# A change to a kernel

A Trainium2 kernel in raw Bass for eight cores. Each change is traced through the code before it is run; then its result is given, and at the end why.

## The inputs

The reference program's inputs, by name, type and shape, before any split over the cores:

~~~text
x: float32 [32, 56, 128]
ctx_768: float32 [32, 1500, 96]
g_xattn: float32 [1]
g_ffn: float32 [1]
L0_xattn_Wq: float32 [128, 128]
L0_xattn_bq: float32 [128]
L0_xattn_Wk: float32 [96, 128]
L0_xattn_bk: float32 [128]
L0_xattn_Wv: float32 [96, 128]
L0_xattn_bv: float32 [128]
L0_xattn_Wo: float32 [128, 128]
L0_xattn_bo: float32 [128]
L0_ffn_Wg: float32 [128, 8]
L0_ffn_bg: float32 [8]
L0_ffn_W1: float32 [8, 128, 512]
L0_ffn_b1: float32 [8, 512]
L0_ffn_W2: float32 [8, 512, 128]
L0_ffn_b2: float32 [8, 128]
~~~

## The kernel

This version passes the check below. Parts that the changes do not touch are left out, as marked.

~~~python
from contextlib import ExitStack
import numpy as np
import concourse.bass as bass
from concourse import mybir
F32 = mybir.dt.float32
F32R = mybir.dt.float32r
ALU = mybir.AluOpType
ACT = mybir.ActivationFunctionType
AX_X = mybir.AxisListType.X
NCORES = 8
P = 128
BATCHES, NQ, D = 32, 56, 128
NK, KD = 1500, 96
HEADS = 16
NE, HID = 8, 512
B = BATCHES // NCORES
TILES = 2
TP = B * NQ // TILES
TOK = B * NQ
HD = D // HEADS
QUADS = 4
QH = HEADS // QUADS
QR = QH * HD
SL = HID // P
NU = NE * SL
KEY_COLS = {"wk": D, "ident": P}
QUERY_COLS = {"wq": D, "bq": 1, "head_mask": HEADS, "quad_mask": QH, "wv": D}
LATER_COLS = {"gate_in": 2, "bo": D, "wo": D, "wg": NE, "bg": NE, "b1": NU, "b2": D, "lower": NE * NE}
def columns(table):
    at, found = 0, {}
    for name, width in table.items():
        found[name] = (at, at + width)
        at += width
    return found, at
KEY_AT, KEY_W = columns(KEY_COLS)
QUERY_AT, QUERY_W = columns(QUERY_COLS)
LATER_AT, LATER_W = columns(LATER_COLS)
def gated_xattn_moe(nc, x, ctxT_in, key_in, query_in, later_in, W1, W2, out):
    CR = KD + 1
    SCALE = float(HD) ** -0.5
    LN_EPS, GATE_EPS = 1e-5, 1e-12
    EULER = float(np.e)
    KT = 12
    KP = NK // KT
    GT = 4
    NG = KT // GT
    CK = GT * KP
    HQ = HEADS * NQ
    HALF = HQ // 2
    QN = QH * NQ
    SR = 3 * QR
    KS = SR + 1
    MT = HQ // P
    MN = MT * NG
    MH = -(-HALF // P)
    PAIRS = HEADS // 2
    PQ = 2 * NQ
    VW = 32
    RB = 32
    VC = 2 * HD + 1
    J, R = 4, 2
    TOP = 2
    SLOTS = 5
    STEPS = 2 * KT
    GROUP = 6
    LAG = 2 * SLOTS
    SB, MB = 3, 3
    EARLY = 7
    SECOND_MAX = [(m, m + 1, g) for g in range(NG) for m in range(MH, MT)]
    MAX_JOBS = [[(m, m + 2, g) for g in range(NG) for m in range(0, MH, 2)] + SECOND_MAX]
    MAX_JOBS += [[(m, m + 1, g) for g in range(NG) for m in range(MH)] + SECOND_MAX] * (B - 1)
    FRONT = [("value", 0, 0), ("max", 0, 0), ("key", 0, 1), ("max", 0, 1), ("query", 1), ("max", 0, 2), ("key", 0, 2),
             ("max", 0, 3), ("value", 0, 1), ("max", 0, 4), ("select",), ("max", 0, 5), ("value", 0, 2),
             ("key", 1, 0), ("row", 0, 0), ("key", 1, 1)]
    KEYS_BY_ACT = 2
    FRONT_BANKS = {("key", 0, 0): "pv", ("value", 0, 0): "second", ("key", 0, 1): "pv", ("key", 0, 2): "second",
                   ("value", 0, 1): "pv", ("key", 1, 0): "first", ("key", 1, 1): "pv"}
    WARM, WARM_COLS = 6, 192
    WORK = [
# ... lines 80 to 87 left out
    GW = SL * TP
    GATE_STEPS = 16
    FIRST_PAIRS = len(MAX_JOBS[0]) - len(SECOND_MAX)
    assert KT * KP == NK and MT * P == HQ and TILES * TP == TOK and TP == 2 * NQ
    with ExitStack() as stack:
        def sb(name, shape, dt=F32):
            return stack.enter_context(nc.sbuf_tensor(name, shape, dt))
        def psum(name, shape):
            return stack.enter_context(nc.psum_tensor(name, shape, F32))
        def sem(name):
            return stack.enter_context(nc.semaphore(name))
# ... lines 99 to 104 left out
        later = sb("later", [P, LATER_W])
        def part_of(packed, table, name):
            return packed[:, table[name][0]:table[name][1]]
        wk_rows, ident = part_of(key_w, KEY_AT, "wk")[0:CR], part_of(key_w, KEY_AT, "ident")
        wq, bq_c, head_mask, quad_mask, wv = (part_of(query_w, QUERY_AT, n) for n in QUERY_COLS)
        wv_rows = wv[0:CR]
        gate_in, bo_b, wo, wg, bg_b, b1_cols, b2_rows, lower = (
            part_of(later, LATER_AT, n) for n in LATER_COLS)
        gate_tanh = sb("gate_tanh", [P, 2])
        bo_gated = sb("bo_gated", [TP, D])
        minus_half = sb("minus_half", [TP, TILES])
        euler = sb("euler", [TP, NE])
        zero = sb("zero", [P, 1])
        x_nat = sb("x_nat", [TP, TILES, D])
        xn = sb("xn", [TP, TILES, D])
        xnT = sb("xnT", [P, TOK])
        stats = [sb(f"stats{n}", [TP, TILES, 6]) for n in range(2)]
        mean_var = [sb(f"mean_var{n}", [TP, TILES, 2]) for n in range(2)]
        var_eps = [sb(f"var_eps{n}", [TP, TILES]) for n in range(2)]
        rstd = [sb(f"rstd{n}", [TP, TILES]) for n in range(2)]
        q_full = sb("q_full", [P, TOK])
        q_round = sb("q_round", [P, TOK], F32R)
        q_low = sb("q_low", [P, TOK], F32R)
        q_mix_all = sb("q_mix", [P, QUADS, TOK])
        q_mix = q_mix_all[0:3 * QR]
        q_h = [sb(f"q_h{k}", [P, HEADS, NQ], F32R) for k in range(2)]
        q_quad = [sb(f"q_quad{k}", [P, QUADS, QN], F32R) for k in range(2)]
        ctx_gelu = sb("ctx_gelu", [P, NE * GW])
        ctxT = [ctx_gelu[0:CR, k * NK:(k + 1) * NK].rearrange("c (t p) -> c t p", p=KP) for k in range(2)]
        ctx_h = sb("ctx_h", [CR, 2, CK], F32R)
        ctx_l = sb("ctx_l", [CR, 2, CK], F32R)
        wk_h = sb("wk_h", [CR, D], F32R)
        wk_l = sb("wk_l", [CR, D], F32R)
        key_h = [sb(f"key_h{k}", [P, KT, KP], F32R) for k in range(2)]
        key_l = [sb(f"key_l{k}", [P, KT, KP], F32R) for k in range(2)]
        keys = sb("keys", [P, 2, QUADS, KT, KP], F32R)
        select = key_l[1][:].rearrange("p t k -> p (t k)")[:, 0:5 * QUADS * QR].rearrange(
            "p (g k r) -> p g k r", g=QUADS, k=5)
        part_max = sb("part_max", [P, MT, NG])
        key_full = sb("key_full", [P, NG, CK])
        neg_max = sb("neg_max", [P, MT, RB])
        max_rows = sb("max_rows", [P, MT, RB])
        val_gelu = sb("val_gelu", [P, NE * GW])
        val_all = val_gelu[:, 0:2 * KT * PAIRS * VC].rearrange("p (k t a d) -> p k t a d", k=2, t=KT, a=PAIRS)
        val = [val_all[0:KP, k] for k in range(2)]
        prob_all = sb("prob_all", [P, SLOTS, HQ])
        prob = [prob_all[0:KP, k] for k in range(SLOTS)]
        warm = prob_all[:, 0, 0:512]
        acc = sb("acc", [P, R, 2, TP])
        den_inv = sb("den_inv", [TP, HEADS])
        heads = sb("heads", [TP, D])
        headsT = sb("headsT", [P, TP])
        x_bo = sb("x_bo", [TP, TILES, D])
        x1 = sb("x1", [TP, TILES, D])
        xn2 = sb("xn2", [TP, D])
        x2T = sb("x2T", [P, TOK])
        w1 = sb("w1", [P, NE, HID])
        w2 = sb("w2", [P, NE, HID])
        gelu = [ctx_gelu[:].rearrange("p (e q) -> p e q", e=NE),
                val_gelu[:].rearrange("p (e q) -> p e q", e=NE)]
        gatesT = sb("gatesT", [P, TOK])
        x_out = sb("x_out", [TP, TILES, D])
        logit = sb("logit", [TP, NE])
        lexp = sb("lexp", [TP, NE])
        gates_all = sb("gates_all", [TP, TILES, P])
        rank = sb("rank", [TP, NE])
        lmax = sb("lmax", [TP, 1])
        lsum = sb("lsum", [TP, 1])
        cmp_gt = sb("cmp_gt", [TP, NE, NE])
        cmp_eq = sb("cmp_eq", [TP, NE, NE])
        table_warm = sb("table_warm", [P, 1])
        x_loaded = sem("x_loaded")
        key_w_loaded = sem("key_w_loaded")
        query_w_loaded = sem("query_w_loaded")
        wv_loaded = sem("wv_loaded")
        later_loaded = sem("later_loaded")
        ctx_loaded = [sem(f"ctx_loaded{k}") for k in range(2)]
        ctx_part = [sem(f"ctx_part{g}") for g in range(NG)]
        ctx_ones_loaded = sem("ctx_ones_loaded")
        w1_loaded = sem("w1_loaded")
        w2_loaded = sem("w2_loaded")
        k_copied = [[sem(f"k{k}_half{n}_copied") for n in range(2)] for k in range(2)]
        k_part_copied = [sem(f"k_part{g}_copied") for g in range(NG)]
        out_stored = sem("out_stored")
        consts_ready = sem("consts_ready")
        first_ones_ready = sem("first_ones_ready")
        ones_copied = sem("ones_copied")
        val_ones_ready = sem("val_ones_ready")
        neg_zeros_ready = sem("neg_zeros_ready")
        warm_ready = sem("warm_ready")
        select_zeros_ready = sem("select_zeros_ready")
        select_ready = sem("select_ready")
        tanh_ready = sem("tanh_ready")
        bo_ready = sem("bo_ready")
        ln_stats = [sem(f"ln{n}_stats") for n in (1, 2)]
        ln_var = [sem(f"ln{n}_var") for n in (1, 2)]
        ln_eps = [sem(f"ln{n}_eps") for n in (1, 2)]
        ln_rstd = [sem(f"ln{n}_rstd") for n in (1, 2)]
        ln_done = [sem(f"ln{n}_done") for n in (1, 2)]
        xn_transposed = sem("xn_transposed")
        xnT_copied = sem("xnT_copied")
        q_projected = sem("q_projected")
        q_copied = [sem(f"q_tile{t}_copied") for t in range(TILES)]
        q_selected = sem("q_selected")
        q_mix_copied = sem("q_mix_copied")
        q_rounded = sem("q_rounded")
        q_split = sem("q_split")
        first_heads_ready = sem("first_heads_ready")
        q_h_ready = sem("q_h_ready")
        q_quad_ready = sem("q_quad_ready")
        wk_h_ready = sem("wk_h_ready")
        wk_l_ready = sem("wk_l_ready")
        ctx_h_ready = sem("ctx_h_ready")
        ctx_l_ready = sem("ctx_l_ready")
        k_projected = sem("k_projected")
        first_h_ready = sem("first_h_ready")
        k_full_ready = sem("k_full_ready")
        k_h_ready = sem("k_h_ready")
        k_l_ready = sem("k_l_ready")
        max_scored = sem("max_scored")
        max_reduced = sem("max_reduced")
        neg_max_ready = sem("neg_max_ready")
        max_transposed = sem("max_transposed")
        rows_placed = sem("rows_placed")
        val_done = sem("val_done")
        val_copied = sem("val_copied")
        scored = sem("scored")
        exp_done = sem("exp_done")
        pv_done = sem("pv_done")
        acc_copied = sem("acc_copied")
        acc_transposed = sem("acc_transposed")
        den_ready = sem("den_ready")
        heads_ready = sem("heads_ready")
        heads_transposed = sem("heads_transposed")
        headsT_copied = sem("headsT_copied")
        projected = sem("projected")
        x_bo_ready = sem("x_bo_ready")
        x1_ready = sem("x1_ready")
        x2_transposed = sem("x2_transposed")
        x2T_ready = sem("x2T_ready")
        logits_done = sem("logits_done")
        gate_step = sem("gate_step")
        gate_exp = sem("gate_exp")
        gates_transposed = sem("gates_transposed")
        gates_copied = sem("gates_copied")
        biases_done = sem("biases_done")
        biases_added = sem("biases_added")
        hidden_done = sem("hidden_done")
        hidden_kept = sem("hidden_kept")
        gelu_done = sem("gelu_done")
        multiplied = sem("multiplied")
        summed = sem("summed")
        units = [(b, t, n) for b in range(B) for n in range(2) for t in range(KT)]
        def units_of(b):
            return STEPS * (b + 1)
        kinds = {
            "m": [("max", b, i) for b in range(B) for i in range(len(MAX_JOBS[b]))][FIRST_PAIRS:],
            "r": [("row", b, n) for b in range(B) for n in range(2)][1:],
            "k": [("key", b, g) for b in range(B) for g in range(NG)][NG + 2:],
# ... lines 264 to 266 left out
            "c": [("round", b, g) for b in range(2, B) for g in range(NG)],
            "g": [("gate", i) for i in range(3, GATE_STEPS, 3)],
            "a": [("acc",)], "d": [("heads",)], "p": [("project",)], "y": [("apply",)], "t": [("tokens",)],
            "l": [("logits",)], "s": [("gates",)], "b": [("biases",)]}
        taken = {letter: iter(jobs) for letter, jobs in kinds.items()}
        steps = {(b, step): [next(taken[letter]) for letter in WORK[b][step]]
                 for b in range(B) for step in range(STEPS)}
        def jobs_after(u):
            return steps[units[u][0], u % STEPS]
        order = [("key", 0, 0)] + FRONT
        for u in range(len(units)):
            order += jobs_after(u)
        max_order = [job[1:] for job in order if job[0] == "max"]
        assert all(order.count(job) == 1 for jobs in kinds.values() for job in jobs)
        late = list(range(EARLY, NE))
        def rows_of(b):
            return 2 * (b + 1)
        def read_of(job):
            if job[0] == "key":
                return k_full_ready, NG * job[1] + job[2] + 1
            if job[0] == "value":
                return val_copied, NG * job[1] + job[2] + 1
            return {"acc": (heads_ready, 1), "heads": (headsT_copied, 1), "project": (x1_ready, 1),
                    "tokens": (x2T_ready, 1), "logits": (gate_step, 1), "gates": (gates_copied, 1),
                    "biases": (biases_added, 1)}[job[0]]
        def max_size(b, i):
            return MAX_JOBS[b][i][1] - MAX_JOBS[b][i][0]
        def maxes_before(b):
            return sum(len(jobs) for jobs in MAX_JOBS[:b])
        max_at = {job: k for k, job in enumerate(max_order)}
        max_slot, max_free = {}, {}
        reader, singles = {}, 0
        for job, k in max_at.items():
            if max_size(*job) == 2:
                max_slot[job] = SB - 1 + 2 * (k % 2)
            else:
                max_slot[job] = SB + singles % MB
                singles += 1
            used = range(max_slot[job], max_slot[job] + max_size(*job))
            max_free[job] = max(reader.get(slot, 0) for slot in used)
            for slot in used:
                reader[slot] = k + 1
        bank_wait = {}
        bank_read = {"misc": (q_copied[1], 1), "pv": None, "first": (q_mix_copied, 1), "second": None}
        for job in order:
            if job[0] not in ("max", "row", "query", "select", "weigh", "hidden", "round", "apply", "gate"):
                bank = FRONT_BANKS.get(job, "misc")
                bank_wait[job] = bank_read[bank]
                bank_read[bank] = read_of(job)
        def bank_of(job):
            return {"misc": misc_ps, "pv": pv_ps, "first": scores_ps[:, 0], "second": scores_ps[:, 1]}[FRONT_BANKS.get(job, "misc")]
        def x_bank(t):
            return misc_ps[:, t * TP:(t + 1) * TP]
        def query_bank(t):
            return scores_ps[:, 0, 0:TP] if t == 0 else misc_ps[:, TOK:TOK + TP]
        def max_banks(b, i):
            return work_ps[:, max_slot[b, i]:max_slot[b, i] + max_size(b, i), 0:CK]
        def row_block(n, k):
            return max_rows[RB * k:RB * k + 1, slice(*((0, MH), (MH, MT))[n])]
        def row_place(b, n, k):
            return q_quad[b % 2][SR:KS].rearrange("p g n -> p (g n)").rearrange("p (m k c) -> p m k c", k=P // RB, c=RB)[
                :, slice(*((0, MH), (MH, MT))[n]), k]
        def keys_copied(b, n):
            return k_copied[b % 2][n], 16 * 3 * (QUADS // 2) * (b // 2 + (n == 1 or b % 2 == 1))
        def prob_of(u):
            return prob[u // 2 % SLOTS][:, u % 2 * HALF:(u % 2 + 1) * HALF]
        def second_bank(k):
            return work_ps[0:TP, (2, 5, 3, 4)[k] if k < 4 else 5 - k % 2, 0:D]
        def hidden_bank(t, e):
            return max_ps[:, e % MB] if t == 0 else work_ps[:, e % 4]
        block = stack.enter_context(nc.Block())
        @block.sync
        def _(sp):
            def load_ctx(b):
                if b == 3:
                    sp.wait_ge(k_projected, NG * 2)
                    sp.wait_ge(val_done, NG * 2)
                sp.dma_start(ctxT[b % 2][0:KD], ctxT_in[b][0:KD].rearrange("c (t p) -> c t p", p=KP)
                             ).then_inc(ctx_loaded[b % 2], 16)
            def load_ctx_ones(k):
                sp.dma_start(ctxT[k][KD:CR], ctxT_in[k][KD:CR].rearrange("c (t p) -> c t p", p=KP)
                             ).then_inc(ctx_ones_loaded, 16)
            def copy_key_rows(b, g, tiles, copied):
                for n, part in enumerate((key_h[b % 2], key_l[b % 2], key_h[b % 2])):
                    sp.dma_start(keys[n * QR:(n + 1) * QR, b % 2, g, tiles].bitcast(F32),
                                 part[g * QR:(g + 1) * QR, tiles].bitcast(F32)).then_inc(copied, 16)
            def copy_keys(b):
                sp.wait_ge(k_l_ready, NG * (b + 1))
                for g in range(QUADS):
                    if b >= 2 and g % 2 == 0:
                        sp.wait_ge(scored, STEPS * (b - 2) + KT * (g // 2 + 1))
                    copy_key_rows(b, g, slice(0, KT), k_copied[b % 2][g // 2])
            def load_weights(src, dst, quarter, loaded):
                experts = slice(2 * quarter, 2 * quarter + 2)
                sp.dma_start(dst[:, experts], src[:, experts]).then_inc(loaded, 16)
            sp.dma_start(x_nat[:], x).then_inc(x_loaded, 16)
            for g in range(NG):
                sp.dma_start(ctxT[0][0:KD, GT * g:GT * g + GT],
                             ctxT_in[0][0:KD, g * CK:(g + 1) * CK].rearrange("c (t p) -> c t p", p=KP)
                             ).then_inc(ctx_part[g], 16)
                if g == 0:
                    for k in range(2):
                        load_ctx_ones(k)
            sp.dma_start(later[:], later_in).then_inc(later_loaded, 16)
            load_ctx(1)
            sp.wait_ge(first_ones_ready, 2)
            for k, first in ((0, 2), (1, 0), (1, 2)):
                sp.dma_start(keys[SR:KS, k, first:first + 2].bitcast(F32), keys[SR:KS, 0, 0:2].bitcast(F32)
                             ).then_inc(ones_copied, 16)
            for g in range(NG):
                sp.wait_ge(k_l_ready, g + 1)
                for quad in range(QUADS // 2):
                    copy_key_rows(0, quad, slice(GT * g, GT * g + GT), k_part_copied[g])
            for quad in range(QUADS // 2, QUADS):
                copy_key_rows(0, quad, slice(0, KT), k_copied[0][1])
            copy_keys(1)
            load_ctx(3)
            copy_keys(2)
            for n in range(4):
                load_weights(W1, w1, n, w1_loaded)
            copy_keys(3)
            for n in range(4):
                load_weights(W2, w2, n, w2_loaded)
            for t in range(TILES):
                sp.wait_ge(summed, NE * (t + 1))
                sp.dma_start(out[:, t], x_out[:, t]).then_inc(out_stored, 16)
            sp.wait_ge(out_stored, 16 * TILES)
        @block.gpsimd
        def _(pool):
            def root(n, t):
                pool.wait_ge(ln_eps[n], t + 1)
                nc.gpsimd.tensor_tensor(out=rstd[n][:, t:t + 1], in0=var_eps[n][:, t:t + 1], in1=minus_half[:, t:t + 1],
                                        op=ALU.pow).then_inc(ln_rstd[n], 1)
            def spread_heads(b, n):
                tokens = slice(b * NQ, (b + 1) * NQ)
                heads8 = slice(n * HEADS // 2, (n + 1) * HEADS // 2)
                if b >= 2:
                    pool.wait_ge(max_reduced, maxes_before(b - 1))
                nc.gpsimd.tensor_tensor(
                    out=q_h[b % 2][:, heads8, :],
                    in0=q_full[:, tokens].rearrange("p (a q) -> p a q", a=1).to_broadcast([P, HEADS // 2, NQ]),
                    in1=head_mask[:, heads8].rearrange("p (h a) -> p h a", a=1).to_broadcast([P, HEADS // 2, NQ]),
                    op=ALU.mult).then_inc(q_h_ready, 1)
            def spread_quads(b):
                tokens = slice(b * NQ, (b + 1) * NQ)
                if b >= 2:
                    pool.wait_ge(scored, units_of(b - 2))
                else:
                    pool.wait_ge(q_mix_copied, QUADS // 2)
                for g in range(QUADS):
                    half = nc.gpsimd.tensor_tensor(
                        out=q_quad[b % 2][0:3 * QR, g].rearrange("p (h q) -> p h q", q=NQ),
                        in0=q_mix[:, g:g + 1, tokens].to_broadcast([3 * QR, QH, NQ]),
                        in1=quad_mask[0:3 * QR].rearrange("p (h a) -> p h a", a=1).to_broadcast([3 * QR, QH, NQ]),
                        op=ALU.mult)
                    if g % 2:
                        half.then_inc(q_quad_ready, 1)
            def gate_exponentials(t):
                pool.wait_ge(gate_step, GATE_STEPS * t + 3)
                nc.gpsimd.tensor_tensor(out=lexp[:], in0=euler[:], in1=logit[:], op=ALU.pow).then_inc(gate_exp, 1)
            def value_ones(k):
                nc.gpsimd.memset(val[k][:, :, :, HD * 2:VC], 1.0).then_inc(val_ones_ready, 1)
            def split_high(b, g):
                i = NG * b + g
                pool.wait_ge(k_full_ready, i + 1)
                if b >= 2 and g == 0:
                    for n in range(b == 2, 2):
                        pool.wait_ge(*keys_copied(b - 2, n))
                    for part_copied in k_part_copied:
                        pool.wait_ge(part_copied, 16 * 3 * QUADS // 2)
                    pool.wait_ge(max_reduced, maxes_before(b - 1))
                nc.gpsimd.tensor_tensor(out=key_h[b % 2][:, GT * g:GT * g + GT].rearrange("c t p -> c (t p)"),
                                        in0=key_full[:, i % NG], in1=zero[:].to_broadcast([P, CK]), op=ALU.add
                                        ).then_inc(k_h_ready, 1)
            def split_low(b, g):
                i = NG * b + g
                tiles = slice(GT * g, GT * g + GT)
                if b < KEYS_BY_ACT:
                    pool.wait_ge(first_h_ready, i + 1)
                    pool.wait_ge(k_full_ready, i + 1)
                else:
                    pool.wait_ge(k_h_ready, i - NG * KEYS_BY_ACT + 1)
                nc.gpsimd.tensor_tensor(out=key_l[b % 2][:, tiles].rearrange("c t p -> c (t p)"),
                                        in0=key_full[:, i % NG],
                                        in1=key_h[b % 2][:, tiles].rearrange("c t p -> c (t p)").bitcast(F32),
                                        op=ALU.subtract).then_inc(k_l_ready, 1)
            def ctx_low(b, g):
                i = NG * (b - 2) + g
                pool.wait_ge(ctx_h_ready, i + 1)
                if i >= 2:
                    pool.wait_ge(k_projected, 2 * NG + i - 1)
                nc.gpsimd.tensor_tensor(out=ctx_l[:, i % 2],
                                        in0=ctxT[b % 2][:, GT * g:GT * g + GT].rearrange("c t p -> c (t p)"),
                                        in1=ctx_h[:, i % 2].bitcast(F32), op=ALU.subtract).then_inc(ctx_l_ready, 1)
            nc.gpsimd.memset(warm, 0.0).then_inc(warm_ready, 1)
            nc.gpsimd.memset(minus_half[:], -0.5).then_inc(consts_ready, 1)
            nc.gpsimd.memset(euler[:], EULER).then_inc(consts_ready, 1)
            nc.gpsimd.memset(zero[:], 0.0).then_inc(consts_ready, 1)
            nc.gpsimd.memset(gates_all[:], 0.0).then_inc(consts_ready, 1)
            nc.gpsimd.memset(select.bitcast(F32), 0.0).then_inc(select_zeros_ready, 1)
            nc.gpsimd.memset(neg_max[:], 0.0).then_inc(neg_zeros_ready, 1)
            pool.wait_ge(consts_ready, 4)
            root(0, 0)
            pool.wait_ge(ln_done[0], 1)
            root(0, 1)
            pool.wait_ge(query_w_loaded, 16)
            pool.wait_ge(q_copied[0], 1)
            spread_heads(0, 1)
            split_low(0, 0)
            split_low(0, 1)
            pool.wait_ge(q_rounded, 1)
            nc.gpsimd.tensor_tensor(out=q_low[:], in0=q_full[:], in1=q_round[:].bitcast(F32), op=ALU.subtract
                                    ).then_inc(q_split, 1)
            split_low(0, 2)
            value_ones(0)
            value_ones(1)
            spread_quads(0)
            spread_heads(1, 0)
            for g in range(2):
                split_low(1, g)
            spread_heads(1, 1)
            split_low(1, 2)
            nc.gpsimd.tensor_tensor(out=wk_h[:], in0=wk_rows, in1=zero[0:CR].to_broadcast([CR, D]), op=ALU.add
                                    ).then_inc(wk_h_ready, 1)
            pool.wait_ge(wk_h_ready, 1)
            nc.gpsimd.tensor_tensor(out=wk_l[:], in0=wk_rows, in1=wk_h[:].bitcast(F32), op=ALU.subtract
                                    ).then_inc(wk_l_ready, 1)
            ctx_low(2, 0)
            spread_quads(1)
            ctx_low(2, 1)
            for n in range(2):
                spread_heads(2, n)
            split_high(2, 0)
            split_low(2, 0)
            ctx_low(2, 2)
            for g in range(1, NG):
                split_high(2, g)
                split_low(2, g)
            spread_quads(2)
            ctx_low(3, 0)
            ctx_low(3, 1)
            for n in range(2):
                spread_heads(3, n)
            split_high(3, 0)
            split_low(3, 0)
            ctx_low(3, 2)
            for g in range(1, NG):
                split_high(3, g)
                split_low(3, g)
            pool.wait_ge(bo_ready, 1)
            nc.gpsimd.tensor_tensor(out=x_bo[:], in0=x_nat[:],
                                    in1=bo_gated[:].rearrange("p (a d) -> p a d", a=1).to_broadcast([TP, TILES, D]),
                                    op=ALU.add).then_inc(x_bo_ready, 1)
            spread_quads(3)
            for t in range(TILES):
                root(1, t)
                gate_exponentials(t)
        @block.scalar
        def _(act):
            act.dma_start(key_w[:], key_in).then_inc(key_w_loaded, 16)
            first, end = QUERY_AT["wv"]
            act.dma_start(query_w[:, 0:first], query_in[:, 0:first]).then_inc(query_w_loaded, 16)
            act.dma_start(query_w[:, first:end], query_in[:, first:end]).then_inc(wv_loaded, 16)
            def key_job(b, g):
                i = NG * b + g
                bank = bank_of(("key", b, g))
                act.wait_ge(k_projected, i + 1)
                if b < KEYS_BY_ACT:
                    nc.scalar.activation(key_h[b][:, GT * g:GT * g + GT],
                                         bank[:, 0:CK].rearrange("c (t p) -> c t p", p=KP),
                                         ACT.Copy).then_inc(first_h_ready, 1)
                    if i == 0:
                        copy_xnT(1)
                if b >= 1:
                    act.wait_ge(k_l_ready, i - NG + 1)
                nc.scalar.activation(key_full[:, i % NG], bank[:, 0:CK], ACT.Copy).then_inc(k_full_ready, 1)
            def copy_xnT(t):
                act.wait_ge(xn_transposed, t + 1)
                nc.scalar.activation(xnT[:, t * TP:(t + 1) * TP], x_bank(t), ACT.Copy
                                     ).then_inc(xnT_copied, 1)
            def row_job(b, n):
                act.wait_ge(max_transposed, 2 * b + n + 1)
                if b >= 2:
                    act.wait_ge(scored, units_of(b - 2))
                for k in range(P // RB):
                    last = nc.scalar.activation(row_place(b, n, k), row_block(n, k), ACT.Copy)
                last.then_inc(rows_placed, 1)
            def round_ctx(b, g):
                i = NG * (b - 2) + g
                act.wait_ge(ctx_loaded[b % 2], 16 * ((b + 1) // 2))
                if i >= 2:
                    act.wait_ge(k_projected, 2 * NG + i - 1)
                nc.scalar.activation(ctx_h[:, i % 2], ctxT[b % 2][:, GT * g:GT * g + GT].rearrange("c t p -> c (t p)"),
                                     ACT.Copy).then_inc(ctx_h_ready, 1)
            def value_job(b, g):
                act.wait_ge(val_done, NG * b + g + 1)
                nc.scalar.activation(val[b % 2][:, GT * g:GT * g + GT, :, 0:2 * HD],
                                     bank_of(("value", b, g))[0:KP].rearrange("k (t p d) -> k t p d", t=GT, d=2 * HD),
                                     ACT.Copy).then_inc(val_copied, 1)
            def finish_acc(b):
                act.wait_ge(pv_done, units_of(b))
                if b == 2:
                    act.wait_ge(acc_transposed, 1)
                half = slice((b % 2) * NQ, (b % 2 + 1) * NQ)
                nc.scalar.activation(acc[:].rearrange("p r a q -> p (r a) q")[:, :, half],
                                     pv_ps[:, 0:R * PQ].rearrange("p (n q) -> p n q", q=NQ),
                                     ACT.Copy).then_inc(acc_copied, 1)
            def do(job):
                if job[0] == "key":
                    key_job(*job[1:])
                elif job[0] == "value":
                    value_job(*job[1:])
                elif job[0] == "row" and job[1] >= 1:
                    row_job(*job[1:])
                elif job[0] == "round":
                    round_ctx(*job[1:])
                elif job[0] == "weigh" and GROUP * (job[1] + 1) % STEPS == 0:
                    finish_acc(GROUP * (job[1] + 1) // STEPS - 1)
            act.wait_ge(key_w_loaded, 16)
            act.wait_ge(select_zeros_ready, 1)
            ident_quads = ident.rearrange("p (g a r) -> p g a r", g=QUADS, a=1)
            nc.scalar.activation(select[:, :, 0:2], ident_quads.to_broadcast([P, QUADS, 2, QR]), ACT.Copy)
# ... lines 589 to 591 left out
            for job in FRONT:
# ... lines 593 to 606 left out
                if job == ("value", 0, NG - 1):
                    act.wait_ge(k_projected, NG)
                    act.dma_start(ctxT[0][0:KD], ctxT_in[2][0:KD].rearrange("c (t p) -> c t p", p=KP)
                                  ).then_inc(ctx_loaded[0], 16)
            for u, (b, t, n) in enumerate(units):
                step = u % STEPS
                act.wait_ge(scored, u + 1)
                if u >= LAG:
                    act.wait_ge(pv_done, u - LAG + 1)
                nc.scalar.activation(prob_of(u), scores_ps[0:KP, u % SB, 0:HALF], ACT.Exp, scale=SCALE
                                     ).then_inc(exp_done, 1)
                if u == 1:
# ... lines 619 to 623 left out
            def gelu_pair(n):
                act.wait_ge(hidden_kept, 2 * n + 2)
                nc.scalar.activation(gelu[0][:, 2 * n:2 * n + 2], gelu[0][:, 2 * n:2 * n + 2], ACT.Gelu
                                     ).then_inc(gelu_done, 1)
            def gelu_second(e):
                if e % 2:
                    act.wait_ge(hidden_kept, NE + e // 2 + 1)
                    nc.scalar.activation(gelu[1][:, e], gelu[1][:, e], ACT.Gelu).then_inc(gelu_done, 1)
                else:
                    act.wait_ge(hidden_done, NE + e + 1)
                    for sl in range(SL):
                        units = slice(sl * TP, (sl + 1) * TP)
                        ins = nc.scalar.activation(gelu[1][:, e, units], hidden_bank(1, e)[:, units],
                                                   ACT.Gelu, bias=b1_cols[:, SL * e + sl:SL * e + sl + 1])
                    ins.then_inc(gelu_done, 1)
# ... lines 639 to 643 left out
        def _(dve):
            def norm_stats(n, t, src):
                nc.vector.bn_stats(stats[n][:, t], src).then_inc(ln_stats[n], 1)
                dve.wait_ge(ln_stats[n], t + 1)
                nc.vector.bn_aggr(mean_var[n][:, t], stats[n][:, t]).then_inc(ln_var[n], 1)
                dve.wait_ge(ln_var[n], t + 1)
                nc.vector.tensor_scalar(var_eps[n][:, t:t + 1], mean_var[n][:, t, 1:2], LN_EPS, None, ALU.add
                                        ).then_inc(ln_eps[n], 1)
            def norm_apply(n, t, dst, src):
                dve.wait_ge(ln_rstd[n], t + 1)
                nc.vector.tensor_scalar(dst, src, mean_var[n][:, t, 0:1], rstd[n][:, t:t + 1],
                                        ALU.subtract, ALU.mult).then_inc(ln_done[n], 1)
            def max_job(b, i):
                m0, m1, g = MAX_JOBS[b][i]
                first = len(MAX_JOBS[b]) - len(SECOND_MAX)
                if b >= 1 and i in (0, first):
                    dve.wait_ge(neg_max_ready, 2 * b - (i == 0))
                dve.wait_ge(max_scored, max_at[b, i] + 1)
                nc.vector.reduce_max(part_max[:, m0:m1, g], max_banks(b, i), AX_X).then_inc(max_reduced, 1)
                if i in (first - 1, len(MAX_JOBS[b]) - 1):
                    negate_max(b, int(i >= first))
            def negate_max(b, n):
# ... lines 666 to 669 left out
                else:
                    dve.wait_ge(neg_zeros_ready, 1)
                nc.vector.tensor_reduce(neg_max[:, first:end, 0], part_max[:, first:end], AX_X, ALU.max, negate=True
                                        ).then_inc(neg_max_ready, 1)
# ... lines 674 to 678 left out
            def place_row(n):
                dve.wait_ge(max_transposed, n + 1)
                for k in range(P // RB):
                    last = nc.vector.reduce_max(row_place(0, n, k),
                                                row_block(n, k).rearrange("p m (c a) -> p m c a", a=1), AX_X)
                last.then_inc(rows_placed, 1)
            def finish_acc():
                dve.wait_ge(pv_done, len(units))
                half = slice((B - 1) % 2 * NQ, ((B - 1) % 2 + 1) * NQ)
                nc.vector.tensor_copy(acc[:].rearrange("p r a q -> p (r a) q")[:, :, half],
                                      pv_ps[:, 0:R * PQ].rearrange("p (n q) -> p n q", q=NQ)).then_inc(acc_copied, 1)
            def denominators(t):
                dve.wait_ge(acc_transposed, t + 1)
                nc.vector.reciprocal(den_inv[:].rearrange("q (n a) -> q n a", a=1),
                                     misc_ps[0:TP, :].rearrange("q (n w) -> q n w", w=VW)[:, :, 2 * HD:2 * HD + 1]
                                     ).then_inc(den_ready, 1)
            def normalise(t):
                v = misc_ps[0:TP, :].rearrange("q (r a j w) -> q r a j w", r=R, a=2, j=J)
                dve.wait_ge(den_ready, t + 1)
                for a in range(2):
                    ins = nc.vector.tensor_tensor(
                        heads[:].rearrange("q (r j a d) -> q r a j d", r=R, j=J, a=2)[:, :, a],
                        v[:, :, a, :, HD * a:HD * a + HD],
                        den_inv[:].rearrange("q (r a j w) -> q r a j w", r=R, a=2, w=1)[:, :, a]
                        .to_broadcast([TP, R, J, HD]), ALU.mult)
                ins.then_inc(heads_ready, 1)
            def copy_headsT(t):
                dve.wait_ge(heads_transposed, t + 1)
                nc.vector.tensor_copy(headsT[:], misc_ps[:, 0:TP]).then_inc(headsT_copied, 1)
            def residual(t):
                dve.wait_ge(projected, t + 1)
                dve.wait_ge(x_bo_ready, 1)
                nc.vector.scalar_tensor_tensor(out=x1[:, t], in0=misc_ps[0:TP, 0:D], scalar=gate_tanh[0:TP, 0:1],
                                               in1=x_bo[:, t], op0=ALU.mult, op1=ALU.add).then_inc(x1_ready, 1)
                dve.wait_ge(x1_ready, t + 1)
                norm_stats(1, t, x1[:, t])
            def copy_tokens(t):
                dve.wait_ge(x2_transposed, t + 1)
                nc.vector.tensor_copy(x2T[:, t * TP:(t + 1) * TP], misc_ps[:, 0:TP]).then_inc(x2T_ready, 1)
# ... lines 718 to 764 left out
            def copy_gates(t):
                dve.wait_ge(gates_transposed, t + 1)
                nc.vector.tensor_copy(gatesT[:, t * TP:(t + 1) * TP], misc_ps[:, 0:TP]).then_inc(gates_copied, 1)
            def add_biases(t):
                dve.wait_ge(biases_done, t + 1)
                nc.vector.tensor_tensor(x_out[:, t], misc_ps[0:TP, 0:D], x1[:, t], ALU.add).then_inc(biases_added, 1)
            def add_expert(k):
                t, e = k // NE, k % NE
                dve.wait_ge(multiplied, k + 1)
                if e == 0:
                    dve.wait_ge(biases_added, t + 1)
                else:
                    dve.wait_ge(summed, k)
                nc.vector.scalar_tensor_tensor(out=x_out[:, t], in0=second_bank(k),
                                               scalar=gates_all[:, t, e:e + 1], in1=x_out[:, t],
                                               op0=ALU.mult, op1=ALU.add).then_inc(summed, 1)
            def keep_hidden(t, e):
                dve.wait_ge(hidden_done, NE * t + e + 1)
                bank = hidden_bank(t, e)
                nc.vector.tensor_tensor(gelu[t][:, e].rearrange("p (s q) -> p s q", s=SL),
                                        bank[:, 0:GW].rearrange("p (s q) -> p s q", s=SL),
                                        b1_cols[:, SL * e:SL * e + SL].rearrange("p (s a) -> p s a", a=1)
                                        .to_broadcast([P, SL, TP]), ALU.add).then_inc(hidden_kept, 1)
            def scale_bias():
                dve.wait_ge(tanh_ready, 1)
                nc.vector.tensor_scalar(bo_gated[:], bo_b[0:TP], gate_tanh[0:TP, 0:1], None, ALU.mult
                                        ).then_inc(bo_ready, 1)
# ... lines 792 to 808 left out
                    copy_tokens(0)
                elif job[0] == "logits":
                    for i in range(3):
                        gate(0, i)
                elif job[0] == "gate":
                    for i in range(job[1], min(GATE_STEPS, job[1] + 3)):
                        gate(0, i)
                elif job[0] == "gates":
                    copy_gates(0)
                elif job[0] == "biases":
                    add_biases(0)
            for g in range(2):
                nc.vector.memset(keys[SR:KS, 0, g].bitcast(F32), 1.0).then_inc(first_ones_ready, 1)
            dve.wait_ge(x_loaded, 16)
            for t in range(TILES):
                norm_stats(0, t, x_nat[:, t])
            for t in range(TILES):
                norm_apply(0, t, xn[:, t], x_nat[:, t])
            dve.wait_ge(q_projected, 1)
            nc.vector.tensor_scalar(q_full[:, 0:TP], query_bank(0), bq_c, None, ALU.add
                                    ).then_inc(q_copied[0], 1)
            dve.wait_ge(q_copied[0], 1)
            heads8 = slice(0, HEADS // 2)
            nc.vector.tensor_tensor(
                q_h[0][:, heads8, :],
                q_full[:, 0:NQ].rearrange("p (a q) -> p a q", a=1).to_broadcast([P, HEADS // 2, NQ]),
                head_mask[:, heads8].rearrange("p (h a) -> p h a", a=1).to_broadcast([P, HEADS // 2, NQ]),
                ALU.mult).then_inc(first_heads_ready, 1)
            for job in FRONT:
                do(job)
            for u, (b, t, n) in enumerate(units):
                for job in jobs_after(u):
                    do(job)
                    if job == ("row", 0, 1):
                        scale_bias()
            for e in late[:-2]:
                keep_hidden(0, e)
            finish_acc()
            for e in late[-2:-1]:
                keep_hidden(0, e)
            denominators(1)
            normalise(1)
            keep_hidden(0, NE - 1)
            copy_headsT(1)
            residual(1)
            add_expert(0)
            norm_apply(1, 1, xn2[:], x1[:, 1])
            add_expert(1)
            copy_tokens(1)
            add_expert(2)
            for i in range(3):
                gate(1, i)
            add_expert(3)
            add_expert(4)
            for e in range(NE):
                if e + 5 < NE:
                    add_expert(e + 5)
                if e % 2:
                    keep_hidden(1, e)
                for i in range(3 + 3 * e, min(GATE_STEPS, 6 + 3 * e)):
                    gate(1, i)
                if e == NE - 2:
                    copy_gates(1)
            add_biases(1)
            for k in range(NE, 2 * NE):
                add_expert(k)
        @block.tensor
        def _(pe):
            mm = nc.tensor.matmul
            def claim(job):
                if bank_wait[job] is not None:
                    pe.wait_ge(*bank_wait[job])
                return bank_of(job)
            def key_job(b, g):
                bank = claim(("key", b, g))
                if b == 0:
                    pe.wait_ge(ctx_part[g], 16)
                elif b == 1 and g == 0:
                    pe.wait_ge(ctx_loaded[1], 16)
                if b < 2:
                    mm(bank[:, 0:CK], wk_rows, ctxT[b % 2][:, GT * g:GT * g + GT], start=True, stop=True
                       ).then_inc(k_projected, 1)
                else:
                    i = NG * (b - 2) + g
                    pe.wait_ge(wk_l_ready, 1)
                    pe.wait_ge(ctx_h_ready, i + 1)
                    mm(bank[:, 0:CK], wk_h[:], ctx_h[:, i % 2], start=True, stop=False)
                    mm(bank[:, 0:CK], wk_l[:], ctx_h[:, i % 2], start=False, stop=False)
                    pe.wait_ge(ctx_l_ready, i + 1)
                    mm(bank[:, 0:CK], wk_h[:], ctx_l[:, i % 2], start=False, stop=True).then_inc(k_projected, 1)
            def first_key_half(n):
                half = slice(n * GT // 2, (n + 1) * GT // 2)
                if n == 0:
                    claim(("key", 0, 0))
                    pe.wait_ge(ctx_part[0], 16)
                    pe.wait_ge(ctx_ones_loaded, 32)
                last = mm(bank_of(("key", 0, 0))[:, n * CK // 2:(n + 1) * CK // 2], wk_rows, ctxT[0][:, half],
                          start=True, stop=True)
                if n == 1:
                    last.then_inc(k_projected, 1)
            def max_job(b, i):
                m0, m1, g = MAX_JOBS[b][i]
                if i == 0:
                    if b == 0:
                        pe.wait_ge(first_heads_ready, 1)
                    else:
                        pe.wait_ge(q_h_ready, 2 * b)
                if m1 >= MH and g == 0:
                    pe.wait_ge(q_h_ready, 2 * b + 1)
                if m0 == 0:
                    if b < KEYS_BY_ACT:
                        pe.wait_ge(first_h_ready, NG * b + g + 1)
                    else:
                        pe.wait_ge(k_h_ready, NG * (b - KEYS_BY_ACT) + g + 1)
                if max_free[b, i]:
                    pe.wait_ge(max_reduced, max_free[b, i])
                banks = max_banks(b, i)
                for m in range(m0, m1):
                    last = mm(banks[:, m - m0], q_h[b % 2][:].rearrange("p h q -> p (h q)")[:, m * P:(m + 1) * P],
                              key_h[b % 2][:, GT * g:GT * g + GT], start=True, stop=True)
                last.then_inc(max_scored, 1)
            def value_job(b, g):
                bank = claim(("value", b, g))
                if (b, g) == (0, 0):
                    pe.wait_ge(wv_loaded, 16)
                if b >= 2 and g == 0:
                    pe.wait_ge(ctx_loaded[b % 2], 16 * ((b + 1) // 2))
                for t in range(GT):
                    last = mm(bank[0:KP, t * D:(t + 1) * D], ctxT[b % 2][:, GT * g + t], wv_rows,
                              start=True, stop=True)
                last.then_inc(val_done, 1)
            def select_quads():
                pe.wait_ge(select_ready, 1)
                pe.wait_ge(q_split, 1)
                pe.wait_ge(*read_of(("key", 0, 2)))
                for g in range(QUADS):
                    place = scores_ps[0:SR, g // 2, (g % 2) * TOK:(g % 2 + 1) * TOK]
                    mm(place, select[:, g, 0:3].rearrange("p k r -> p (k r)"), q_round[:],
                       start=True, stop=False)
                    last = mm(place, select[:, g, 2:5].rearrange("p k r -> p (k r)"), q_low[:],
                              start=False, stop=True)
                last.then_inc(q_selected, 1)
            def score_unit(u):
                b, t, n = units[u]
                if b == 0 and n == 0 and t % GT == 0:
                    pe.wait_ge(k_part_copied[t // GT], 16 * 3 * QUADS // 2)
                if t == 0:
                    if b or n:
                        pe.wait_ge(*keys_copied(b, n))
                    pe.wait_ge(q_quad_ready, 2 * b + n + 1)
                    if u == 0:
                        pe.wait_ge(first_ones_ready, 2)
                        pe.wait_ge(*read_of(("key", 1, 0)))
                    else:
                        pe.wait_ge(ones_copied, 16 * 3)
                    pe.wait_ge(rows_placed, 2 * b + n + 1)
                if u >= SB:
                    pe.wait_ge(exp_done, u - SB + 1)
                for g in (2 * n, 2 * n + 1):
                    last = mm(scores_ps[0:KP, u % SB, (g % 2) * QN:(g % 2 + 1) * QN], keys[0:KS, b % 2, g, t],
                              q_quad[b % 2][0:KS, g], start=True, stop=True)
                last.then_inc(scored, 1)
            def value_unit(u):
                b, t, r = units[u]
                pe.wait_ge(exp_done, u + 1)
                if t == 0 and r == 0:
                    pe.wait_ge(val_copied, NG * (b + 1))
                    if b == 0:
                        pe.wait_ge(*read_of(("key", 1, 1)))
                    pe.wait_ge(val_ones_ready, min(b + 1, 2))
                    if b >= 1:
                        pe.wait_ge(acc_copied, b)
                for j in range(J):
                    last = mm(pv_ps[VW * j:VW * j + VC, r * PQ:(r + 1) * PQ], val[b % 2][:, t, J * r + j, :],
                              prob_of(u)[:, j * PQ:(j + 1) * PQ], start=(t == 0 and r == 0), stop=(t == KT - 1),
                              skip_group_check=True)
                last.then_inc(pv_done, 1)
            def transpose_acc(t):
                pe.wait_ge(acc_copied, 2 * t + 2)
                if t == 0:
                    claim(("acc",))
                else:
                    pe.wait_ge(biases_added, 1)
                for n in range(2 * R):
                    last = nc.tensor.transpose(misc_ps[0:TP, n * P:(n + 1) * P], acc[:, n // 2, n % 2], ident)
                last.then_inc(acc_transposed, 1)
            def transpose_heads(t):
                pe.wait_ge(heads_ready, t + 1)
                if t == 0:
                    claim(("heads",))
                nc.tensor.transpose(misc_ps[:, 0:TP], heads[:], ident[0:TP, 0:TP]).then_inc(heads_transposed, 1)
            def project(t):
                pe.wait_ge(headsT_copied, t + 1)
                if t == 0:
                    claim(("project",))
                mm(misc_ps[0:TP, 0:D], headsT[:], wo, start=True, stop=True).then_inc(projected, 1)
            def transpose_tokens(t):
                pe.wait_ge(ln_done[1], t + 1)
                if t == 0:
                    claim(("tokens",))
                nc.tensor.transpose(misc_ps[:, 0:TP], xn2[:], ident[0:TP, 0:TP]).then_inc(x2_transposed, 1)
            def make_logits(t):
                pe.wait_ge(x2T_ready, t + 1)
                if t == 0:
                    claim(("logits",))
                mm(misc_ps[0:TP, 0:NE], x2T[:, t * TP:(t + 1) * TP], wg, start=True, stop=True).then_inc(logits_done, 1)
            def transpose_gates(t):
                pe.wait_ge(gate_step, GATE_STEPS * (t + 1))
                if t == 0:
                    claim(("gates",))
                nc.tensor.transpose(misc_ps[:, 0:TP], gates_all[:, t], ident[0:TP, 0:TP]
                                    ).then_inc(gates_transposed, 1)
            def weigh_biases(t):
                pe.wait_ge(gates_copied, t + 1)
                if t == 0:
                    claim(("biases",))
                mm(misc_ps[0:TP, 0:D], gatesT[:, t * TP:(t + 1) * TP], b2_rows, start=True, stop=True
                   ).then_inc(biases_done, 1)
# ... lines 1027 to 1059 left out
            def keep_warm():
                mm(max_ps[:, MB - 1, 0:WARM_COLS], warm[:, 0:P], warm[:, 0:WARM_COLS], start=True, stop=True)
            def transpose_x(t):
                pe.wait_ge(ln_done[0], t + 1)
                if t:
                    pe.wait_ge(xnT_copied, t)
                nc.tensor.transpose(x_bank(t), xn[:, t], ident[0:TP, 0:TP]).then_inc(xn_transposed, 1)
            def project_queries(t):
                pe.wait_ge(xnT_copied, t + 1)
                if t == 0:
                    pe.wait_ge(query_w_loaded, 16)
                mm(query_bank(t), wq, xnT[:, t * TP:(t + 1) * TP], start=True, stop=True
                   ).then_inc(q_projected, 1)
# ... lines 1073 to 1143 left out
def _packed(table, width, parts):
    a = np.zeros((P, width), np.float32)
    for name, v in parts.items():
        a[0:v.shape[0], table[name][0]:table[name][1]] = v
    return a
def kernel(x, ctx_768, g_xattn, g_ffn, L0_xattn_Wq, L0_xattn_bq, L0_xattn_Wk, L0_xattn_bk, L0_xattn_Wv, L0_xattn_bv,
# ... lines 1150 to 1152 left out
    def rows(v):
        return np.broadcast_to(np.asarray(v).reshape(1, -1), (P, np.asarray(v).size))
# ... lines 1155 to 1171 left out
    xs = np.asarray(x).reshape(NCORES, TILES, TP, D).transpose(0, 2, 1, 3)
    ctxs = np.asarray(ctx_768).reshape(NCORES, B, NK, KD).transpose(0, 1, 3, 2)
    ctxs = np.concatenate([ctxs, np.ones((NCORES, B, 1, NK), np.float32)], axis=2)
    in_maps = [{"x": np.ascontiguousarray(xs[c]), "ctxT": np.ascontiguousarray(ctxs[c]), "key": key_in,
                "query": query_in, "later": later, "W1": W1, "W2": W2} for c in range(NCORES)]
    nc = bacc.Bacc("TRN2", target_bir_lowering=False, num_devices=1)
    args = [nc.dram_tensor(f"{n}_dram", a.shape, F32, kind="ExternalInput").ap() for n, a in in_maps[0].items()]
    out = nc.dram_tensor("out_dram", (TP, TILES, D), F32, kind="ExternalOutput").ap()
# ... lines 1180 to 1185 left out
~~~

## The check

Each version is built for the chip and then run in the instruction-level simulator with its race detector on. The run must end, and the outputs must be finite and agree with the reference within bounds. A version can fail by a data race, a semaphore race, a deadlock, NaN or inf, wrong values, a read of memory that it has not written, or a refusal by the build. The simulator fills memory that was never written with NaN and refuses most reads of bytes that still belong to an earlier tile.

## Change 1, to the kernel above

~~~diff
--- before.py
+++ after.py
@@ -181,6 +181,7 @@
         ctx_loaded = [sem(f"ctx_loaded{k}") for k in range(2)]
         ctx_part = [sem(f"ctx_part{g}") for g in range(NG)]
         ctx_ones_loaded = sem("ctx_ones_loaded")
+        ctx_ones_set = sem("ctx_ones_set")
         w1_loaded = sem("w1_loaded")
         w2_loaded = sem("w2_loaded")
         k_copied = [[sem(f"k{k}_half{n}_copied") for n in range(2)] for k in range(2)]
@@ -343,9 +344,6 @@
                     sp.wait_ge(val_done, NG * 2)
                 sp.dma_start(ctxT[b % 2][0:KD], ctxT_in[b][0:KD].rearrange("c (t p) -> c t p", p=KP)
                              ).then_inc(ctx_loaded[b % 2], 16)
-            def load_ctx_ones(k):
-                sp.dma_start(ctxT[k][KD:CR], ctxT_in[k][KD:CR].rearrange("c (t p) -> c t p", p=KP)
-                             ).then_inc(ctx_ones_loaded, 16)
             def copy_key_rows(b, g, tiles, copied):
                 for n, part in enumerate((key_h[b % 2], key_l[b % 2], key_h[b % 2])):
                     sp.dma_start(keys[n * QR:(n + 1) * QR, b % 2, g, tiles].bitcast(F32),
@@ -364,9 +362,8 @@
                 sp.dma_start(ctxT[0][0:KD, GT * g:GT * g + GT],
                              ctxT_in[0][0:KD, g * CK:(g + 1) * CK].rearrange("c (t p) -> c t p", p=KP)
                              ).then_inc(ctx_part[g], 16)
-                if g == 0:
-                    for k in range(2):
-                        load_ctx_ones(k)
+            sp.dma_start(ctxT[1][KD:CR], ctxT_in[1][KD:CR].rearrange("c (t p) -> c t p", p=KP)
+                         ).then_inc(ctx_ones_loaded, 16)
             sp.dma_start(later[:], later_in).then_inc(later_loaded, 16)
             load_ctx(1)
             sp.wait_ge(first_ones_ready, 2)
@@ -466,6 +463,10 @@
             nc.gpsimd.memset(select.bitcast(F32), 0.0).then_inc(select_zeros_ready, 1)
             nc.gpsimd.memset(neg_max[:], 0.0).then_inc(neg_zeros_ready, 1)
             pool.wait_ge(consts_ready, 4)
+            pool.wait_ge(select_zeros_ready, 1)
+            pool.wait_ge(neg_zeros_ready, 1)
+            nc.gpsimd.memset(ctxT[0][KD:CR], 1.0).then_inc(ctx_ones_set, 1)
+            pool.wait_ge(ctx_ones_set, 1)
             root(0, 0)
             pool.wait_ge(ln_done[0], 1)
             root(0, 1)
@@ -885,6 +886,7 @@
                     pe.wait_ge(ctx_part[g], 16)
                 elif b == 1 and g == 0:
                     pe.wait_ge(ctx_loaded[1], 16)
+                    pe.wait_ge(ctx_ones_loaded, 16)
                 if b < 2:
                     mm(bank[:, 0:CK], wk_rows, ctxT[b % 2][:, GT * g:GT * g + GT], start=True, stop=True
                        ).then_inc(k_projected, 1)
@@ -901,7 +903,7 @@
                 if n == 0:
                     claim(("key", 0, 0))
                     pe.wait_ge(ctx_part[0], 16)
-                    pe.wait_ge(ctx_ones_loaded, 32)
+                    pe.wait_ge(ctx_ones_set, 1)
                 last = mm(bank_of(("key", 0, 0))[:, n * CK // 2:(n + 1) * CK // 2], wk_rows, ctxT[0][:, half],
                           start=True, stop=True)
                 if n == 1:
~~~

### Trace

**Step 1. Hunks in order.**
- Declares semaphore `ctx_ones_set`.
- SP: removes `load_ctx_ones`, which loaded row 96 of `ctxT[0]` and `ctxT[1]`, each adding 16 to `ctx_ones_loaded`.
- SP: removes both calls at `g == 0`; after the three context parts, issues one DMA of row 96 into `ctxT[1]`, `ctx_ones_loaded` +16.
- Pool: adds waits on `select_zeros_ready` and `neg_zeros_ready`, a memset of `ctxT[0][KD:CR]` to 1.0 with `ctx_ones_set` +1, and a wait on it, before `root(0, 0)`.
- PE `key_job`: for `b == 1 and g == 0`, adds a wait for `ctx_ones_loaded` 16.
- PE `first_key_half`: `ctx_ones_loaded` 32 becomes `ctx_ones_set` 1.

**Step 2. Bytes and value of the memset.** `KD` is 96 and `CR` is 97, so the slice is partition 96 alone. `ctxT[0]` covers columns 0 to 1499 of `ctx_gelu`, seen as 12 by 125. The removed DMA wrote those same 1500 words. Its source was `np.ones((NCORES, B, 1, NK), np.float32)`, so every word was 1.0; the new value is identical. The other writers at the start, `ctxT[0][0:KD, ...]`, touch partitions 0 to 95 only. `ctxT[1]` begins at column 1500. No overlap exists with either.

**Step 3. Is the operand legal for Pool?** It is an SBUF fp32 view, and dim 0 steps one tensor row with count 1. The later dims step 125 and 1 words and stay within 1500, inside the 3584-column row. The start is element-aligned. The Trainium skill's SBUF page takes partitions from dim 0 alone, and this view obeys that. Partition 96 is also a quadrant start; DVE already memsets a single row there, since `SR = 3 * QR` is 96 in `keys[SR:KS, 0, g]`. Pool reaches it with the core that owns partitions 96 to 111. The view is plain F32, so no rounding dtype enters.

**Step 4. Can the Pool prefix stall?** The seven leading memsets need no input. They raise `consts_ready` to 4, and `select_zeros_ready` and `neg_zeros_ready` to 1 each. The two new waits are therefore met by earlier instructions on the same queue. The new memset raises `ctx_ones_set` to 1, and the wait after it passes. Then `root(0, 0)` waits for `ln_eps[0]`, which DVE raises from `x_loaded`. Nothing before the memset depends on PE, so PE waiting on the memset closes no cycle.

**Step 5. First key matmul.** `first_key_half(0)` waits for `ctx_part[0]` 16 and `ctx_ones_set` 1, then reads `ctxT[0][:, 0:2]` over 97 partitions. `first_key_half(1)` reads tiles 2 and 3 behind the same waits on PE. The increment is attached to the memset itself, so it fires on completion across the Q7 cores. The call site lies partly in left-out lines, but the wait sits inside the helper at `n == 0`.

**Step 6. Later readers of row 96 in `ctxT[0]` on PE.** `order = [("key", 0, 0)] + FRONT` puts `value 0 0`, `key 0 1`, `key 0 2`, `value 0 1` and `value 0 2` after the first key. PE has already observed `ctx_ones_set`. Their remaining waits, such as `ctx_part[1]` in key 0 1, are unchanged; value 0 1 follows key 0 1, and value 0 2 follows key 0 2.

**Step 7. Batch 2 readers, on other engines.** `round_ctx(2, 0)` on ACT reads all 97 rows after `ctx_loaded[0]` reaches 16. Does anything order ACT after the Pool memset? Before issuing that reload, ACT executes `act.wait_ge(k_projected, NG)`. The value 3 includes the first key matmul, which PE issued after observing the memset. The chain memset, PE, ACT holds. `ctx_low(2, g)` runs on Pool, behind its own `pool.wait_ge(ctx_ones_set, 1)`. The batch-2 value job on PE is covered by step 5. The reload writes rows 0 to 95, so row 96 keeps its ones.

**Step 8. Row 96 of `ctxT[1]`.** Its first printed reader is `key_job(1, 0)`, near the end of `FRONT`. That job now waits for `ctx_loaded[1]` 16 and `ctx_ones_loaded` 16. `("key", 1, 1)` follows. Key 1 2 and every batch-1 value job come from the unit work, after all of `FRONT`, so PE has already passed the wait. Could a batch-1 value job slip ahead? `FRONT` lists values of batch 0 only, which answers that.

**Step 9. Batch 3 on ACT, Pool and PE.** `load_ctx(3)` is held by `sp.wait_ge(k_projected, NG * 2)`, that is 6, which includes key 1 0 and hence the ones DMA. `round_ctx(3, 0)` waits for `ctx_loaded[1]` 32, reachable only after that DMA. So ACT is ordered after the row-96 write. `ctx_low(3, g)` waits for `ctx_h_ready`, which ACT increments afterwards. PE's value job of batch 3 follows its earlier observation. The two increments of `ctx_loaded[1]` remain separated by the same SP wait.

**Step 10. Semaphore values.** `ctx_ones_loaded` now has exactly one DMA and one printed wait for 16, the full increment. The Trainium skill's DMA page says only the full 16 means all data landed, and the wait asks exactly that. With one DMA in flight on it, no second transfer can fill the count. `ctx_ones_set` has one increment and two waits for 1. No printed line still asks for 32. Left-out ACT, PE and loop lines might name `ctx_ones_loaded`; nothing printed suggests it, and no guess is made. One more semaphore beside roughly a hundred stays within the 256 on the core, of which some are reserved.

**Step 11. SP order.** The ones DMA is issued before `later` and `load_ctx(1)`, and before `sp.wait_ge(first_ones_ready, 2)`. No wait precedes it, so key 1 0 cannot starve. PE does not lean on DMA issue order: it waits on both semaphores.

**Step 12. Reuse of `ctx_gelu` at the end.** `keep_hidden(0, e)` writes `gelu[0]` over these bytes. The memset is observed by PE before its first key, and the `ctxT[1]` ones DMA before key 1 0. DVE waits for `hidden_done` from later PE matmuls, so both old writes are ordered ahead of it. The hidden order itself is partly left out and untouched.

**Step 13. Weighing.** No fault was found in values, range, counts or progress. The riskiest new access is the ACT read of the Pool-written row in `round_ctx(2, 0)`; `act.wait_ge(k_projected, NG)` closes it through PE's `pe.wait_ge(ctx_ones_set, 1)`. For the other row, `pe.wait_ge(ctx_ones_loaded, 16)` before key 1 0 closes the read. The version is expected to pass.

Verdict before the run: it passes the check (chance of passing: 94 in 100).

### Result

The version passed the check.

## Why change 1 passed

A near version failed with a data race:

~~~text
RaceCondition: Serialization hazard (Pool instruction with Q7 core 6 writing SBUF partitions 96-111 then Pool instruction with Q7 core 0 writing SBUF partitions 96-111): the earlier instruction is Pool instruction #10 and engine Pool is only synchronized with Pool instructions through #4 when the current instruction issues; two Q7 cores both reading, or both writing, the same 16 SBUF partitions at the same time can corrupt data and hang the Pool engine (seen on trn2 hardware). Make the Pool engine wait for the earlier instruction's completion before it issues the current one.
Earlier instruction:
[cut]
~~~

From that version to this one:

~~~diff
--- before.py
+++ after.py
@@ -462,7 +462,10 @@
             nc.gpsimd.memset(gates_all[:], 0.0).then_inc(consts_ready, 1)
             nc.gpsimd.memset(select.bitcast(F32), 0.0).then_inc(select_zeros_ready, 1)
-            nc.gpsimd.memset(ctxT[0][KD:CR], 1.0).then_inc(ctx_ones_set, 1)
             nc.gpsimd.memset(neg_max[:], 0.0).then_inc(neg_zeros_ready, 1)
             pool.wait_ge(consts_ready, 4)
+            pool.wait_ge(select_zeros_ready, 1)
+            pool.wait_ge(neg_zeros_ready, 1)
+            nc.gpsimd.memset(ctxT[0][KD:CR], 1.0).then_inc(ctx_ones_set, 1)
+            pool.wait_ge(ctx_ones_set, 1)
             root(0, 0)
             pool.wait_ge(ln_done[0], 1)
~~~

The place that could most easily break is the new memset of `ctxT[0][KD:CR]`. It starts at partition 96, and in a Pool compute instruction the Q7 cores are counted from the operand's start. Q7 core 0 therefore writes it, while core 6 serves partitions 96-111 in memsets that start at partition 0. The cores are not ordered against each other by issue order; the Trainium skill's GPSIMD page says that consecutive Pool instructions are no barrier. That two cores writing the same 16 partitions can corrupt data or hang Pool is the message's rule.

The near version issued this memset directly after that of `select`, before any Pool wait. The message names core 6 writing, then core 0 writing, with Pool synchronized only through #4. The earlier instruction is likely the `select` memset, though its text is cut.

This version first waits for `consts_ready` 4, `select_zeros_ready` 1 and `neg_zeros_ready` 1. The `warm` memset has no wait of its own; likely each core's own queue order covers it, since core 6 also serves the later, awaited memsets. Afterwards `pool.wait_ge(ctx_ones_set, 1)` holds `root(0, 0)`, whose 112 partitions put core 6 back on 96-111. A version without only that last wait was not run.

On a chip. No chip run of this version is shown, and a pass in the simulator leaves that open.

The trace in hindsight. The forecast was right, but no step reached the risk that decides the case.

Step 3 is false: "Pool reaches it with the core that owns partitions 96 to 111". With start partition 96, it is core 0; core 6 has those partitions only in operands that start at 0. Step 4 asked only whether the added waits could stall, not which cores they separate. Step 13 is false in its ranking: "The riskiest new access is the ACT read"; the riskiest is the Pool write between Pool instructions that start at partition 0.

The chains through PE in steps 5 to 9 hold. Step 5's call site and step 10's search for other uses of `ctx_ones_loaded` touched left-out lines; the pass reveals no fault there in the simulator.

To carry over. When a Pool compute instruction is added whose operand starts at a partition other than 0, count its Q7 cores from that start, and check for a completion wait both before and after it against neighbouring Pool instructions that reach the same 16 partitions through a different core.
